# A change to a kernel

A Trainium2 kernel in raw Bass. Each change is traced through the code before it is run; then its result is given, and at the end why.

## The inputs

The reference program's inputs, by name, type and shape:

~~~text
x: float32 [16, 256, 512]
ctx_2048: float32 [16, 256, 512]
L0_attn_Wq: float32 [512, 512]
L0_attn_bq: float32 [512]
L0_attn_Wk: float32 [512, 512]
L0_attn_bk: float32 [512]
L0_attn_Wv: float32 [512, 512]
L0_attn_bv: float32 [512]
L0_attn_Wo: float32 [512, 512]
L0_attn_bo: float32 [512]
L0_attn_slopes: float32 [16]
L0_xattn_ssm_kernel: float32 [32, 512]
L0_xattn_D: float32 [32]
L0_ffn_router_gate: float32 [8, 512]
L0_ffn_expert_gate_up: float32 [8, 512, 512]
L0_ffn_expert_down: float32 [8, 256, 512]
~~~

## The kernel

This version passes the check below. Parts that the changes do not touch are left out, as marked.

~~~python
from contextlib import ExitStack
import concourse.bass as bass
from concourse import mybir
F32 = mybir.dt.float32
F32R = mybir.dt.float32r
BF16 = mybir.dt.bfloat16
I32 = mybir.dt.int32
U32 = mybir.dt.uint32
ALU = mybir.AluOpType
ACT = mybir.ActivationFunctionType
AX_X = mybir.AxisListType.X
P = 128
# ... lines 13 to 17 left out
def wait_apart(engine, semaphore, value, passed):
    engine.wait_ge(semaphore, value)
    engine.sem_inc(passed, 1)
# ... lines 21 to 33 left out
        last = pool.tensor_tensor(out, out, scratch, ALU.mult)
# ... lines 35 to 38 left out
def build_decoder(nc, x, ctx_t, wq_t, bq, wk_t, bk, wv_t, bv, wo_t, bo, slopes,
                  ssm_kernel, ssm_d, router_t, gate_up, down, out):
    B, T, E = x.shape
    H = slopes.shape[0]
    DH = E // H
    TT = T // P
    EC = E // P
    NT = B * TT
    HPC = P // DH
    Q_SCALE = DH ** -0.5
    SH = ssm_kernel.shape[0]
# ... lines 50 to 55 left out
    with ExitStack() as whole:
        def sem(name):
            return whole.enter_context(nc.semaphore(name))
        def sbuf(name, shape, dt=F32, scope=whole):
            return scope.enter_context(nc.sbuf_tensor(name, shape, dt))
        def psum(name, shape, scope):
            return scope.enter_context(nc.psum_tensor(name, shape, F32))
        passed = sem("passed")
# ... lines 64 to 84 left out
        kernel_pad = nc.dram_tensor("kernel_pad", [SH, P + E], F32)
# ... lines 86 to 93 left out
        with ExitStack() as scope:
            def sb(name, shape, dt=F32):
                return sbuf(name, shape, dt, scope)
            WEIGHT_BUFS = 2
            wq, wk, wv = [[sb(f"{name}_{part}", [P, EC, E], F32R) for part in ("hi", "lo")]
                          for name in ("wq", "wk", "wv")]
            xn_t = [sb(f"xn_t_{part}", [P, EC, T], F32R) for part in ("hi", "lo")]
            q_hi, q_lo, k_hi, k_lo = [sb(name, [P, EC, T], F32R) for name in ("q_hi", "q_lo", "k_hi", "k_lo")]
            x_in = [sb(f"x_in{i}", [P, TT, E]) for i in range(2)]
            xn = sb("xn", [P, TT, E])
            x1_stats_of = sb("x1_stats_of", [P, TT, 6])
            x1_moments_of = sb("x1_moments_of", [P, TT, 2])
            stats = sb("stats", [P, TT, 6])
            moments = sb("moments", [P, TT, 2])
            rstd = sb("rstd", [P, TT])
            x_mid = [sb(f"x_mid{i}", [P, TT, E]) for i in range(2)]
# ... lines 110 to 116 stand in the diff
            dist_neg = sb("dist_neg", [P, T + P])
            alibi = [sb(f"alibi{i}", [P, T + P]) for i in range(2)]
            kernel_row = sb("kernel_row", [SH, P + E])
            d_col = sb("d_col", [SH, 1])
            q_stack = sb("q_stack", [3 * DH, HPC, EC, T], F32R)
            k_stack = sb("k_stack", [3 * DH, HPC, EC, T], F32R)
            v = [sb(f"v{i}", [P, TT, E]) for i in range(2)]
# ... lines 124 to 136 left out
            o_norm = sb("o_norm", [P, HPC, T])
            o_t = [sb(f"o_t_{part}", [P, EC, T], F32R) for part in ("hi", "lo")]
# ... lines 139 to 148 left out
            small_load = sem("small_load")
            kernel_store = sem("kernel_store")
# ... lines 151 to 155 left out
            kernel_ready = sem("kernel_ready")
            stats_ready = sem("stats_ready")
            moments_ready = sem("moments_ready")
            rstd_ready = sem("rstd_ready")
            rstd_step = sem("rstd_step")
            xn_ready = sem("xn_ready")
            bias_added = sem("bias_added")
            xt_done = sem("xt_done")
            xt_kept = sem("xt_kept")
            q_done = sem("q_done")
            q_kept = sem("q_kept")
            k_done = sem("k_done")
            k_kept = sem("k_kept")
            v_done = sem("v_done")
            v_kept = sem("v_kept")
            inv_spread = sem("inv_spread")
            inv_kept = sem("inv_kept")
            inv_wide_ready = sem("inv_wide_ready")
            o_hi_kept = sem("o_hi_kept")
            o_lo_kept = sem("o_lo_kept")
            wo_done = sem("wo_done")
            x1_ready = sem("x1_ready")
            x1_stats = sem("x1_stats")
            x1_aggregated = sem("x1_aggregated")
            x1_moments = sem("x1_moments")
            x1_rstd_step = sem("x1_rstd_step")
            scores_ready = sem("scores_ready")
# ... lines 183 to 188 left out
            o_kept = sem("o_kept")
            def after(k, par):
                return (k, 1) if par == 0 else (k + 1, 0)
            def before(k, par):
                return (k, 0) if par == 1 else (k - 1, 1)
            def batch(k, par):
                return k * 2 + par
# ... lines 196 to 215 stand in the diff
                def load_x(k, par):
                    b = batch(k, par)
                    if not (isinstance(k, int) and k == 0):
                        sp.wait_ge(xn_ready, b * TT - TT)
                        sp.wait_ge(bias_added, b * TT - TT)
                    sp.dma_start(x_in[par][:], x_tiles[:, ds(b * TT, TT), :]).then_inc(x_load[par], 16)
                def store_x1(k, par):
                    b = batch(k, par)
                    sp.wait_ge(x1_ready, b * TT + TT)
                    sp.dma_start(x1_tiles[:, ds(b * TT, TT), :], x_mid[par][:]).then_inc(x1_stored[par], 16)
# ... lines 226 to 228 left out
                for src in (wq_t, wk_t, wv_t, wo_t):
                    for half in range(2):
                        if n >= WEIGHT_BUFS:
                            sp.wait_ge(w_ready, n + 1 - WEIGHT_BUFS)
                        if src is wo_t:
                            by_quad = src.rearrange("(c r d) f -> c d r f", c=EC, r=HPC)
                            for c in range(EC):
                                sp.dma_start(w_in[n % WEIGHT_BUFS][c * DH:c * DH + DH, :, :],
                                             by_quad[c][:, 2 * half:2 * half + 2, :]).then_inc(w_load[n % WEIGHT_BUFS], 16)
                        else:
                            sp.dma_start(w_in[n % WEIGHT_BUFS][:],
                                         src.rearrange("(h c p) f -> h p c f", h=2, p=P)[half])\
                                .then_inc(w_load[n % WEIGHT_BUFS], 16)
# ... lines 242 to 257 stand in the diff
                    sp.wait_ge(stack_load[r], B * STACK_LOADS)
                for par in range(2):
                    sp.wait_ge(x1_stored[par], GB // 2 * 16)
# ... lines 261 to 263 left out
                for par in range(2):
                    store_x1(B // 2 - 1, par)
                for par in range(2):
                    sp.wait_ge(x1_stored[par], B // 2 * 16)
                sp.wait_ge(kernel_store, 16)
            @block.gpsimd
            def _(pool):
# ... lines 271 to 275 left out
                pool.memset(kernel_row[:, 0:P], 0.0).then_inc(kernel_ready, 1)
# ... lines 277 to 279 left out
                def rstd_of(k, par):
                    wait_apart(pool, moments_ready, batch(k, par) * TT + TT, passed)
                    reciprocal_sqrt(pool, rstd[:], moments[:, :, 1], var_eps[:, 0:TT], newton[:, 0:TT], rstd_step,
# ... lines 283 to 313 stand in the diff
                    if not is_first(k, par):
                        wait_apart(pool, inv_spread, b * 2, passed)
                    for tt in range(TT):
# ... lines 317 to 332 stand in the diff
                reciprocal_sqrt(pool, all_rstd[:, 0:GT], all_moments[:, 0:GT, 1], var_eps[:, 0:GT], newton[:, 0:GT],
# ... lines 334 to 345 stand in the diff
                                last = pe.transpose(ps_proj[:, half, c * T + tt * P:c * T + tt * P + P],
# ... lines 347 to 356 stand in the diff
                    for e in range(EC):
                        for w_part, x_part in PARTS:
                            last = pe.matmul(ps_proj[:, half, c * T:c * T + T], w[w_part][:, e, f * P:f * P + P],
                                             xn_t[x_part][:, e, :], start=(e == 0 and w_part == x_part == 0),
                                             stop=(e == EC - 1 and w_part == 1))
                    if c == 1:
                        last.then_inc(done, 1)
                def token_rows(rows, w, tt, piece):
                    for e in (2 * piece, 2 * piece + 1):
                        for x_part, w_part in PARTS:
                            last = pe.matmul(ps_proj[:, tt, :], rows[x_part][:, e, tt * P:tt * P + P], w[w_part][:, e, :],
# ... lines 368 to 393 stand in the diff
                def scores(k, par, h):
                    b = batch(k, par)
                    r, c = h // EC, h % EC
                    if c == 0:
                        pe.wait_ge(stack_load[r], b * STACK_LOADS + STACK_LOADS)
                    if not is_first(k, par, h):
                        pe.wait_ge(max_ready, head(k, par, h) - 1)
# ... lines 401 to 403 left out
                    last.then_inc(scores_ready, 1)
                def probs_transposes(k, par, h):
                    pe.wait_ge(probs_ready, head(k, par, h) + 1)
# ... lines 407 to 413 left out
                def pv(k, par, r):
                    b = batch(k, par)
                    if r == 0:
                        pe.wait_ge(v_kept, b * TT + TT)
                    if r % 2 == 0 and not is_first(k, par):
                        pe.wait_ge(o_kept, b * 2 - 1 + r // 2)
                    for parity in range(2):
                        pe.wait_ge(probs_t_kept[parity], b * (H // 2) + (r + 1) * (HPC // 2))
                    for jt in range(TT):
                        for c in range(EC):
                            h = r * EC + c
                            features = slice(HEADS[h] * DH, HEADS[h] * DH + DH)
# ... lines 426 to 498 stand in the diff
                        f = 2 * half + c
                        dve.wait_ge(q_kept, n + (2 + c))
                        dve.scalar_tensor_tensor(q_lo[:, f, :], ps_proj[:, half, c * T:c * T + T], bq_col[:, f:f + 1],
                                                 q_hi[:, f, :], ALU.add, ALU.subtract).then_inc(q_kept, 1)
                def keep_k_lo(k, par, half):
                    n = batch(k, par) * (2 * EC) + half * 4
                    for c in range(2):
                        f = 2 * half + c
# ... lines 507 to 515 stand in the diff
                    dve.tensor_scalar(alibi[h % 2][:], dist_neg[:], slope_scaled[:, HEADS[h]:HEADS[h] + 1], None,
                                      ALU.mult).then_inc(alibi_ready, 1)
                def score_max(k, par, h):
                    g = head(k, par, h)
                    if not is_first(k, par, h):
                        dve.wait_ge(probs_ready, g - 1)
                    dve.wait_ge(alibi_ready, g + 1)
                    wait_apart(dve, scores_ready, g + 1, passed)
# ... lines 524 to 528 left out
                def keep_probs_t(k, par, h):
                    g = head(k, par, h)
                    dve.wait_ge(probs_t_ready, g + 1)
                    if not (is_first(k, par) and h < 2 * EC):
                        dve.wait_ge(pv_ready, quad(k, par, h // EC) - 1)
                    dve.tensor_copy(probs_t[h % (2 * HPC)][:], ps_probs_t[h % 2][:]).then_inc(probs_t_kept[h % 2], 1)
                def invert_sums(k, par):
                    b = batch(k, par)
                    dve.wait_ge(probs_ready, b * H + H)
                    dve.reciprocal(inv_sum[:], row_sum[par][:]).then_inc(inv_ready, 1)
                def normalise_o(k, par):
                    b = batch(k, par)
                    for half in range(2):
                        dve.wait_ge(pv_ready, b * HPC + 2 * half + 2)
                        dve.wait_ge(inv_kept, b * 2 + (half + 1))
# ... lines 544 to 576 stand in the diff
                            score_max(*nxt, 0)
                        if h + 2 < H:
# ... lines 579 to 611 stand in the diff
                def split_lo(n):
                    w, half = halves[n]
# ... lines 614 to 628 stand in the diff
                dve.wait_ge(alibi_step, 2)
                dve.tensor_tensor(dist_neg[:], dist_neg[:], dist[:], ALU.min).then_inc(alibi_step, 1)
                dve.tensor_scalar(slope_scaled[:], slope_row[:], 1 / Q_SCALE, None, ALU.mult).then_inc(alibi_step, 1)
                dve.tensor_tensor(kernel_row[:, P:P + 1], kernel_row[:, P:P + 1], d_col[:],
                                  ALU.add).then_inc(kernel_ready, 2)
                for half in range(2):
                    keep_q_lo(0, 0, half)
                split_lo(4)
# ... lines 637 to 644 stand in the diff
                head_alibi(0, 0, 0)
                head_alibi(0, 0, 1)
                score_max(0, 0, 0)
                dve.wait_ge(free_rows_store, 16)
                steps(dve, step)
                last = (B // 2 - 1, 1)
                if H - 1 in VECTOR_HEADS:
                    keep_probs_t(*last, H - 1)
                invert_sums(*last)
                normalise_o(*last)
# ... lines 655 to 670 stand in the diff
                        for r in range(HPC):
                            act.wait_ge(stack_load[r], batch(k, par) * STACK_LOADS)
                    if half:
                        act.wait_ge(q_kept, batch(k, par) * (2 * EC) + 4)
                    for c in range(2):
                        f = 2 * half + c
                        act.activation(q_hi[:, f, :], ps_proj[:, half, c * T:c * T + T], ACT.Identity,
                                       bias=bq_col[:, f:f + 1]).then_inc(q_kept, 1)
                def keep_k_hi(k, par, half):
                    act.wait_ge(k_done, batch(k, par) * 2 + (half + 1))
                    if half == 0 and not is_first(k, par):
                        for r in range(HPC):
                            act.wait_ge(stack_load[r], batch(k, par) * STACK_LOADS)
                    if half:
                        act.wait_ge(k_kept, batch(k, par) * (2 * EC) + 4)
                    for c in range(2):
                        f = 2 * half + c
                        act.activation(k_hi[:, f, :], ps_proj[:, half, c * T:c * T + T], ACT.Identity,
                                       bias=bk_col[:, f:f + 1]).then_inc(k_kept, 1)
                def exponentials(k, par, h):
# ... lines 691 to 694 left out
                    for tt in range(TT):
                        last = act.activation(probs[h % 2][:, tt, :], neg_scores[h % 2][:, tt, :], ACT.Exp,
                                              bias=neg_max[par][:, h, tt:tt + 1], scale=-1.0,
                                              accum_out=row_sum[par][:, tt, h:h + 1])
                    last.then_inc(probs_ready, 1)
                def keep_probs_t(k, par, h):
                    g = head(k, par, h)
                    act.wait_ge(probs_t_ready, g + 1)
                    if not (is_first(k, par) and h < 2 * EC):
                        act.wait_ge(pv_ready, quad(k, par, h // EC) - 1)
                    act.activation(probs_t[h % (2 * HPC)][:], ps_probs_t[h % 2][:], ACT.Copy).then_inc(probs_t_kept[h % 2], 1)
                def keep_inverses(k, par):
                    for half in range(2):
                        act.wait_ge(inv_spread, batch(k, par) * 2 + (half + 1))
# ... lines 709 to 719 stand in the diff
                            keep_probs_t(*prev, H - 1)
                        if h and h - 1 not in VECTOR_HEADS:
                            keep_probs_t(k, par, h - 1)
                        if h + 1 < H:
# ... lines 724 to 744 stand in the diff
                def split_hi(n):
                    w, half = halves[n]
                    act.wait_ge(w_load[n % WEIGHT_BUFS], n // WEIGHT_BUFS * 16 + (EC * 16 if w is wo else 16))
                    act.activation(w[0][:, 2 * half:2 * half + 2, :], w_in[n % WEIGHT_BUFS][:], ACT.Copy)\
# ... lines 749 to 764 stand in the diff
                act.wait_ge(w_ready, 8)
                act.wait_ge(free_rows_store, 16)
                act.wait_ge(alibi_step, 4)
                steps(act, step)
                if H - 1 not in VECTOR_HEADS:
                    keep_probs_t(B // 2 - 1, 1, H - 1)
                keep_inverses(B // 2 - 1, 1)
# ... lines 772 to 781 left out
            def sb(name, shape, dt=F32):
                return sbuf(name, shape, dt, scope)
# ... lines 784 to 861 left out
                def x_transposes(g, k, par):
                    n = k * 2 + (par + g * GB)
                    pe.wait_ge(c_xn, n * TT + TT)
                    pe.wait_ge(c_xt_kept, n + (1 - 2 + XT_START))
                    for c in range(EC):
                        for tt in range(TT):
                            last = pe.transpose(ps_y[par][:, c, tt * P:tt * P + P], xn_g[par][:, tt, c * P:c * P + P],
                                                ident[:])
                    last.then_inc(c_xt_done, 1)
# ... lines 871 to 920 left out
                def normalise(g, k, par):
                    n = k * 2 + (par + g * GB)
                    dve.wait_ge(c_xt_done, n + (1 - 2 + XT_DONE_START))
                    for tt in range(TT):
                        t = n * TT + tt
                        dve.tensor_scalar(xn_g[par][:, tt, :], row(x_res, t), all_moments[:, ds(t, 1), 0], all_rstd[:, ds(t, 1)],
                                          ALU.subtract, ALU.mult).then_inc(c_xn, 1)
# ... lines 928 to 987 left out
            def sb(name, shape, dt=F32):
                return sbuf(name, shape, dt, scope)
# ... lines 990 to 1539 left out
def kernel(x, ctx_2048, L0_attn_Wq, L0_attn_bq, L0_attn_Wk, L0_attn_bk, L0_attn_Wv, L0_attn_bv,
# ... lines 1541 to 1545 left out
    B, T, E = x.shape
# ... lines 1547 to 1570 left out
~~~

## The check

Each version is built for the chip and then run in the instruction-level simulator with its race detector on. The run must end, and the outputs must be finite and agree with the reference within bounds. A version can fail by a data race, a semaphore race, a deadlock, NaN or inf, wrong values, a read of memory that it has not written, or a refusal by the build. The simulator fills memory that was never written with NaN and refuses most reads of bytes that still belong to an earlier tile.

## Change 1, to the kernel above

~~~diff
--- before.py
+++ after.py
@@ -110,7 +110,7 @@
             wo = [sb(f"wo_{part}", [P, EC, E], F32R) for part in ("hi", "lo")]
             bq_col = sb("bq_col", [P, EC])
             bk_col = sb("bk_col", [P, EC])
-            bv_row = sb("bv_row", [P, E])
+            bv_col = sb("bv_col", [P, HPC])
             bo_row = sb("bo_row", [P, E])
             slope_row = sb("slope_row", [P, H])
             slope_scaled = sb("slope_scaled", [P, H])
@@ -196,20 +196,27 @@
             def head(k, par, h):
                 return k * (2 * H) + (par * H + h)
             HEADS = [c * HPC + r for r in range(HPC) for c in range(EC)]
-            INV_SLOT, NORM_SLOT = 1, 2
-            O_SLOTS, Q_SLOTS, K_SLOTS, V_SLOTS = (4, 5, 5, 6), (7, 8, 8, 9), (9, 10, 10, 11), (12, 13, 14, 15)
-            VECTOR_HEADS = (1, 5, 9, 13)
+            SPREAD_SLOT, NORM_SLOT, O_LO_SLOT = 1, 2, 4
+            Q_SLOTS, K_SLOTS, O_SLOTS, V_SLOTS = (3, 4, 5, 6), (7, 8, 9, 10), (11, 11, 12, 12), (13, 14, 14, 15)
+            X1_SLOTS = (13, 14)
+            BIAS_SLOT, STATS_SLOTS, RSTD_SLOT, XN_SLOTS = 1, (6, 7), 7, (11, 12)
+            VECTOR_HEADS = (2, 6, 15)
             STACK_LOADS = 6 * 16
+            SMALL_LOADS = 10
+            def after_next(k, par):
+                return k + 1, par
             def quad(k, par, r):
                 return batch(k, par) * HPC + r
             def is_first(k, par, h=0):
                 return isinstance(k, int) and k == 0 and par == 0 and h < 2
             def steps(eng, emit):
-                emit(0, 0, False, True)
-                with eng.Fori(0, B // 2 - 1) as k:
-                    emit(k, 1, True, True)
-                    emit(k + 1, 0, True, True)
-                emit(B // 2 - 1, 1, True, False)
+                emit(0, 0, False, True, True)
+                with eng.Fori(0, B // 2 - 2) as k:
+                    emit(k, 1, True, True, True)
+                    emit(k + 1, 0, True, True, True)
+                emit(B // 2 - 2, 1, True, True, True)
+                emit(B // 2 - 1, 0, True, True, False)
+                emit(B // 2 - 1, 1, True, False, False)
             block = scope.enter_context(nc.Block())
             @block.sync
             def _(sp):
@@ -242,16 +249,30 @@
                         n += 1
                 sp.wait_ge(free_row_step, 2)
                 sp.dma_start(row_table.rearrange("(p k) c -> p k c", p=P), free_rows[:]).then_inc(free_rows_store, 16)
-                load_x(1, 0)
-                load_x(1, 1)
-                sp.wait_ge(kernel_ready, 3)
-                sp.dma_start(kernel_pad[:, :], kernel_row[:]).then_inc(kernel_store, 16)
-                with sp.Fori(2, B // 2) as k:
-                    for par in range(2):
-                        store_x1(k - 2, par)
-                        load_x(k, par)
-                for par in range(2):
-                    store_x1(B // 2 - 2, par)
+                def stack(k, par, r, q_part):
+                    wait_apart(sp, q_kept if q_part else k_kept, batch(k, par) * (2 * EC) + 2 * EC, passed)
+                    if not is_first(k, par):
+                        wait_apart(sp, scores_ready, head(k, par, r * EC) + EC - H, passed)
+                    to, parts = (q_stack, (q_hi, q_lo, q_hi)) if q_part else (k_stack, (k_hi, k_hi, k_lo))
+                    for n, part in enumerate(parts):
+                        sp.dma_start(to[n * DH:n * DH + DH, r, :, :].bitcast(F32),
+                                     part[r * DH:r * DH + DH, :, :].bitcast(F32))\
+                            .then_inc(stack_load[r], 16)
+                STACK_ORDER = ((0, True), (1, True), (0, False), (1, False), (2, True), (2, False), (3, True), (3, False))
+                def step(k, par, has_before, has_after, has_after_next):
+                    if has_after_next:
+                        load_x(*after_next(k, par))
+                    if not has_before:
+                        sp.wait_ge(kernel_ready, 3)
+                        sp.dma_start(kernel_pad[:, :], kernel_row[:]).then_inc(kernel_store, 16)
+                    if has_after:
+                        for r, q_part in STACK_ORDER:
+                            stack(*after(k, par), r, q_part)
+                    if has_before and has_after:
+                        store_x1(*before(k, par))
+                for r, q_part in STACK_ORDER:
+                    stack(0, 0, r, q_part)
+                steps(sp, step)
                 sp.wait_ge(v_done, B * TT)
                 sp.wait_ge(bias_added, B * TT)
                 for r in range(HPC):
@@ -283,31 +304,16 @@
                                     batch(k, par) * RSTD_OPS, rstd_ready, passed)
                 def add_output_bias(k, par):
                     b = batch(k, par)
-                    pool.wait_ge(small_load, 16 * 7)
-                    wait_apart(pool, xn_ready, b * TT + TT, passed)
+                    pool.wait_ge(small_load, 16 * SMALL_LOADS)
+                    wait_apart(pool, x_load[par], k * 16 + 16, passed)
                     if not (isinstance(k, int) and k == 0):
                         wait_apart(pool, x1_stored[par], k * 16, passed)
                         wait_apart(pool, x1_stats, b * TT - TT, passed)
                     for tt in range(TT):
                         pool.tensor_tensor(x_mid[par][:, tt, :], x_in[par][:, tt, :], bo_row[:], ALU.add)\
                             .then_inc(bias_added, 1)
-                def stack(k, par, r, q_part):
-                    b = batch(k, par)
-                    wait_apart(pool, q_kept if q_part else k_kept, b * (2 * EC) + 2 * EC, passed)
-                    if not is_first(k, par):
-                        wait_apart(pool, scores_ready, head(k, par, r * EC) + EC - H, passed)
-                    to, parts = (q_stack, (q_hi, q_lo, q_hi)) if q_part else (k_stack, (k_hi, k_hi, k_lo))
-                    for n, part in enumerate(parts):
-                        pool.dma_start(to[n * DH:n * DH + DH, r, :, :], part[r * DH:r * DH + DH, :, :])\
-                            .then_inc(stack_load[r], 16)
-                STACK_ORDER = [(0, True), (1, True), (2, True), (0, False), (1, False), (2, False), (3, True), (3, False)]
-                STACK_SLOTS = (8, 9, 10, 11, 12, 13, 14, 15)
                 rstd_of(0, 0)
                 rstd_of(0, 1)
-                add_output_bias(0, 0)
-                for r in range(HPC):
-                    for q_part in (True, False):
-                        stack(0, 0, r, q_part)
                 def widen_inverses(k, par):
                     b = batch(k, par)
                     wait_apart(pool, inv_ready, b + 1, passed)
@@ -317,16 +323,14 @@
                         last = pool.tensor_copy(inv_wide[:, tt, :].rearrange("p (h d) -> p h d", d=DH),
                                                 inv_sum[:, tt, :].unsqueeze(2).to_broadcast([P, H, DH]))
                     last.then_inc(inv_wide_ready, 1)
-                def step(k, par, has_before, has_after):
+                def step(k, par, has_before, has_after, has_after_next):
                     for i in range(H):
                         if has_before and i == 0:
                             widen_inverses(*before(k, par))
-                        if has_before and has_after and i == 1:
-                            rstd_of(*after(k, par))
-                        if has_after and i == 7:
-                            add_output_bias(*after(k, par))
-                        if has_after and i in STACK_SLOTS:
-                            stack(*after(k, par), *STACK_ORDER[STACK_SLOTS.index(i)])
+                        if i == BIAS_SLOT:
+                            add_output_bias(k, par)
+                        if has_after_next and i == RSTD_SLOT:
+                            rstd_of(*after_next(k, par))
                 steps(pool, step)
                 widen_inverses(B // 2 - 1, 1)
                 pool.wait_ge(x1_moments, GB)
@@ -334,12 +338,12 @@
                                 x1_rstd_step, 0, x1_rstd, passed)
             @block.tensor
             def _(pe):
-                def x_transposes(k, par, bank_read, read):
+                def x_transposes(k, par):
                     b = batch(k, par)
                     pe.wait_ge(xn_ready, b * TT + TT)
                     for half in range(2):
-                        if bank_read is not None:
-                            pe.wait_ge(bank_read, read + half)
+                        if not is_first(k, par):
+                            pe.wait_ge(v_kept, b * TT - TT + half + 1)
                         for c in range(2):
                             for tt in range(TT):
                                 e = 2 * half + c
@@ -347,10 +351,12 @@
                                                     xn[:, tt, e * P:e * P + P], ident[:])
                         last.then_inc(xt_done, 1)
                 PARTS = ((0, 0), (0, 1), (1, 0))
-                def q_or_k(k, par, half, c, w, done):
+                def q_or_k(k, par, half, c, w, done, inverses_read):
                     b = batch(k, par)
                     if c == 0 and w is wq:
                         pe.wait_ge(xt_kept, b * 4 + 4)
+                        if inverses_read:
+                            pe.wait_ge(inv_kept, b * 2 - 4 + half + 1)
                     elif c == 0:
                         pe.wait_ge(q_kept, b * (2 * EC) + (4 * half + 4))
                     f = 2 * half + c
@@ -368,26 +374,34 @@
                                              start=(e == 0 and w_part == x_part == 0),
                                              stop=(e == EC - 1 and x_part == 1))
                     return last
-                def v_rows(k, par, tt, piece):
+                def v_rows(k, par, tt, piece, rows_added):
                     if piece == 0:
                         pe.wait_ge(k_kept, batch(k, par) * (2 * EC) + (4 * tt + 4))
+                        if rows_added:
+                            pe.wait_ge(x1_ready, batch(k, par) * TT - 2 * TT + tt + 1)
                     last = token_rows(xn_t, wv, tt, piece)
                     if piece == 1:
                         last.then_inc(v_done, 1)
-                def spread_inverses(k, par, v_read):
+                def spread_inverses(k, par, used_by):
                     pe.wait_ge(inv_wide_ready, batch(k, par) + 1)
                     for half in range(2):
-                        if v_read is not None:
-                            pe.wait_ge(v_kept, v_read + half)
+                        if used_by == "x":
+                            pe.wait_ge(xt_kept, batch(k, par) * 4 + (2 * 4 + 2 * half + 2))
+                        elif used_by == "v":
+                            pe.wait_ge(v_kept, batch(k, par) * TT + TT + half + 1)
+                        else:
+                            pe.wait_ge(x1_ready, batch(k, par) * TT - TT + half + 1)
                         for c in range(2):
                             r = 2 * half + c
                             for tt in range(TT):
                                 last = pe.transpose(ps_proj[:, half, c * T + tt * P:c * T + tt * P + P],
                                                     inv_wide[:, tt, r * P:r * P + P], ident[:])
                         last.then_inc(inv_spread, 1)
-                def output_rows(k, par, tt, piece):
+                def output_rows(k, par, tt, piece, keys_after):
                     if piece == 0:
-                        pe.wait_ge(o_lo_kept, batch(k, par) * 2 + 2)
+                        pe.wait_ge(o_lo_kept, batch(k, par) * HPC + HPC)
+                        if keys_after:
+                            pe.wait_ge(k_kept, batch(k, par) * (2 * EC) + 4 * EC + (4 * tt + 4))
                     last = token_rows(o_t, wo, tt, piece)
                     if piece == 1:
                         last.then_inc(wo_done, 1)
@@ -426,73 +440,68 @@
                             last = pe.matmul(ps_o[c * DH:c * DH + DH, r, :], v[par][:, jt, features],
                                              probs_t[h % (2 * HPC)][:, jt, :], start=(jt == 0), stop=(jt == TT - 1))
                     last.then_inc(pv_ready, 1)
-                def step(k, par, has_before, has_after):
+                def step(k, par, has_before, has_after, has_after_next):
                     b, prev, nxt = batch(k, par), before(k, par), after(k, par)
                     for h in range(H):
                         if h + 2 < H:
                             scores(k, par, h + 2)
                         elif has_after:
                             scores(*nxt, h + 2 - H)
-                        if has_before and h == INV_SLOT:
-                            spread_inverses(*prev, b * TT + 1)
-                        for n, slot in enumerate(O_SLOTS):
-                            if has_before and h == slot:
-                                output_rows(*prev, n // 2, n % 2)
-                        if has_after and h == O_SLOTS[-1]:
-                            if has_before:
-                                x_transposes(*nxt, x1_ready, b * TT - TT + 1)
-                            else:
-                                x_transposes(*nxt, v_kept, 1)
-                        if has_after:
-                            for n in range(4):
-                                if h == Q_SLOTS[n]:
-                                    q_or_k(*nxt, n // 2, n % 2, wq, q_done)
-                                if h == K_SLOTS[n]:
-                                    q_or_k(*nxt, n // 2, n % 2, wk, k_done)
-                                if h == V_SLOTS[n]:
-                                    v_rows(*nxt, n // 2, n % 2)
+                        if has_after and h == 0:
+                            x_transposes(*nxt)
+                        if has_before and h == SPREAD_SLOT:
+                            spread_inverses(*prev, "x" if has_after else "v")
+                        for n in range(4):
+                            if has_after and h == Q_SLOTS[n]:
+                                q_or_k(*nxt, n // 2, n % 2, wq, q_done, has_before)
+                            if has_after and h == K_SLOTS[n]:
+                                q_or_k(*nxt, n // 2, n % 2, wk, k_done, False)
+                            if has_before and h == O_SLOTS[n]:
+                                output_rows(*prev, n // 2, n % 2, has_after)
+                            if has_after and h == V_SLOTS[n]:
+                                v_rows(*nxt, n // 2, n % 2, has_before)
                         probs_transposes(k, par, h)
                         if h and h % EC == 0:
                             pv(k, par, h // EC - 1)
                         elif h == 0 and has_before:
                             pv(*prev, HPC - 1)
                 pe.wait_ge(consts, 2)
-                x_transposes(0, 0, None, 0)
+                x_transposes(0, 0)
                 for w, done, halves in ((wq, q_done, 2), (wk, k_done, 4)):
                     pe.wait_ge(w_ready, halves)
                     for n in range(4):
-                        q_or_k(0, 0, n // 2, n % 2, w, done)
+                        q_or_k(0, 0, n // 2, n % 2, w, done, False)
                 pe.wait_ge(w_ready, 6)
                 for n in range(4):
-                    v_rows(0, 0, n // 2, n % 2)
+                    v_rows(0, 0, n // 2, n % 2, False)
                 pe.wait_ge(w_ready, 8)
                 scores(0, 0, 0)
                 scores(0, 0, 1)
                 steps(pe, step)
                 pv(B // 2 - 1, 1, HPC - 1)
-                spread_inverses(B // 2 - 1, 1, None)
+                spread_inverses(B // 2 - 1, 1, "rows")
                 for n in range(4):
-                    output_rows(B // 2 - 1, 1, n // 2, n % 2)
+                    output_rows(B // 2 - 1, 1, n // 2, n % 2, False)
             @block.vector
             def _(dve):
-                def token_stats(k, par):
+                def token_stats(k, par, tt):
                     dve.wait_ge(x_load[par], k * 16 + 16)
-                    for tt in range(TT):
-                        dve.bn_stats(stats[:, tt, :], x_in[par][:, tt, :]).then_inc(stats_ready, 1)
-                def token_moments(k, par):
+                    dve.bn_stats(stats[:, tt, :], x_in[par][:, tt, :]).then_inc(stats_ready, 1)
+                    if tt == 0:
+                        return
                     wait_apart(dve, stats_ready, batch(k, par) * TT + TT, passed)
-                    for tt in range(TT):
-                        dve.bn_aggr(moments[:, tt, :], stats[:, tt, :]).then_inc(moments_ready, 1)
+                    for t in range(TT):
+                        dve.bn_aggr(moments[:, t, :], stats[:, t, :]).then_inc(moments_ready, 1)
                 def normalise(k, par, tt):
                     dve.wait_ge(rstd_ready, batch(k, par) + 1)
                     dve.tensor_scalar(xn[:, tt, :], x_in[par][:, tt, :], moments[:, tt, 0:1], rstd[:, tt:tt + 1],
                                       ALU.subtract, ALU.mult).then_inc(xn_ready, 1)
-                def keep_t_lo(k, par, to, kept):
+                def keep_t_lo(k, par):
                     for half in range(2):
-                        dve.wait_ge(kept, batch(k, par) * 4 + (2 * half + 1))
-                        dve.tensor_tensor(to[1][:, 2 * half:2 * half + 2, :],
+                        dve.wait_ge(xt_kept, batch(k, par) * 4 + (2 * half + 1))
+                        dve.tensor_tensor(xn_t[1][:, 2 * half:2 * half + 2, :],
                                           ps_proj[:, half, :].rearrange("p (c t) -> p c t", t=T),
-                                          to[0][:, 2 * half:2 * half + 2, :], ALU.subtract).then_inc(kept, 1)
+                                          xn_t[0][:, 2 * half:2 * half + 2, :], ALU.subtract).then_inc(xt_kept, 1)
                 def keep_q_lo(k, par, half):
                     n = batch(k, par) * (2 * EC) + half * 4
                     for c in range(2):
@@ -507,9 +516,6 @@
                         dve.wait_ge(k_kept, n + (2 + c))
                         dve.scalar_tensor_tensor(k_lo[:, f, :], ps_proj[:, half, c * T:c * T + T], bk_col[:, f:f + 1],
                                                  k_hi[:, f, :], ALU.add, ALU.subtract).then_inc(k_kept, 1)
-                def keep_v(k, par, tt):
-                    dve.wait_ge(v_done, batch(k, par) * TT + (tt + 1))
-                    dve.tensor_tensor(v[par][:, tt, :], ps_proj[:, tt, :], bv_row[:], ALU.add).then_inc(v_kept, 1)
                 def head_alibi(k, par, h):
                     if not is_first(k, par, h):
                         dve.wait_ge(max_ready, head(k, par, h) - 1)
@@ -544,33 +550,30 @@
                         dve.tensor_tensor(o_norm[:, 2 * half:2 * half + 2, :], ps_o[:, 2 * half:2 * half + 2, :],
                                           inv_b[:, 2 * half:2 * half + 2, :], ALU.mult).then_inc(o_kept, 1)
                 def keep_o_lo(k, par):
-                    for half in range(2):
-                        dve.wait_ge(o_hi_kept, batch(k, par) * 2 + (half + 1))
-                        dve.tensor_tensor(o_t[1][:, 2 * half:2 * half + 2, :], o_norm[:, 2 * half:2 * half + 2, :],
-                                          o_t[0][:, 2 * half:2 * half + 2, :], ALU.subtract).then_inc(o_lo_kept, 1)
+                    for r in range(HPC):
+                        dve.wait_ge(o_hi_kept, batch(k, par) * HPC + (r + 1))
+                        dve.scalar_tensor_tensor(o_t[1][:, r, :], o_norm[:, r, :], bv_col[:, r:r + 1], o_t[0][:, r, :],
+                                                 ALU.add, ALU.subtract).then_inc(o_lo_kept, 1)
                 def add_attention(k, par, tt):
                     b = batch(k, par)
                     dve.wait_ge(wo_done, b * TT + (tt + 1))
                     dve.wait_ge(bias_added, b * TT + TT)
                     dve.tensor_tensor(x_mid[par][:, tt, :], ps_proj[:, tt, :], x_mid[par][:, tt, :],
                                       ALU.add).then_inc(x1_ready, 1)
-                def x1_statistics(k, par):
+                def x1_statistics(k, par, tt):
                     b = batch(k, par)
-                    dve.wait_ge(x1_ready, b * TT + TT)
-                    for tt in range(TT):
-                        dve.bn_stats(x1_stats_of[:, tt, :], x_mid[par][:, tt, :]).then_inc(x1_stats, 1)
+                    dve.wait_ge(x1_ready, b * TT + (tt + 1))
+                    dve.bn_stats(x1_stats_of[:, tt, :], x_mid[par][:, tt, :]).then_inc(x1_stats, 1)
+                    if tt == 0:
+                        return
                     wait_apart(dve, x1_stats, b * TT + TT, passed)
-                    for tt in range(TT):
-                        dve.bn_aggr(x1_moments_of[:, tt, :], x1_stats_of[:, tt, :]).then_inc(x1_aggregated, 1)
+                    for t in range(TT):
+                        dve.bn_aggr(x1_moments_of[:, t, :], x1_stats_of[:, t, :]).then_inc(x1_aggregated, 1)
                     dve.wait_ge(x1_aggregated, b * TT + TT)
                     dve.tensor_copy(all_moments[:, ds(b * TT, TT), :], x1_moments_of[:]).then_inc(x1_moments, 1)
-                def step(k, par, has_before, has_after):
+                def step(k, par, has_before, has_after, has_after_next):
                     prev, nxt = before(k, par), after(k, par)
                     for h in range(H):
-                        if h == 0 and has_before and H - 1 in VECTOR_HEADS:
-                            keep_probs_t(*prev, H - 1)
-                        if h and h - 1 in VECTOR_HEADS:
-                            keep_probs_t(k, par, h - 1)
                         if h + 1 < H:
                             score_max(k, par, h + 1)
                         elif has_after:
@@ -579,33 +582,33 @@
                             head_alibi(k, par, h + 2)
                         elif has_after:
                             head_alibi(*nxt, h + 2 - H)
+                        if h == 0 and has_before and H - 1 in VECTOR_HEADS:
+                            keep_probs_t(*prev, H - 1)
+                        if h and h - 1 in VECTOR_HEADS:
+                            keep_probs_t(k, par, h - 1)
                         if has_before and h == 0:
                             invert_sums(*prev)
                         if has_before and h == NORM_SLOT:
                             normalise_o(*prev)
-                        if has_before and h == NORM_SLOT + 1:
+                        if has_before and h == O_LO_SLOT:
                             keep_o_lo(*prev)
-                        if has_before and h in (O_SLOTS[1], O_SLOTS[3]):
-                            add_attention(*prev, O_SLOTS.index(h) // 2)
-                        if has_before and h == O_SLOTS[3] + 1:
-                            x1_statistics(*prev)
-                        if has_after:
-                            if h == 0 and has_before:
-                                token_stats(*nxt)
-                                token_moments(*nxt)
-                            if h in (2, 3):
-                                normalise(*nxt, h - 2)
-                            if h == O_SLOTS[-1]:
-                                keep_t_lo(*nxt, xn_t, xt_kept)
-                            for half in range(2):
-                                if h == Q_SLOTS[2 * half + 1]:
-                                    keep_q_lo(*nxt, half)
-                                if h == K_SLOTS[2 * half + 1]:
-                                    keep_k_lo(*nxt, half)
-                                if h == V_SLOTS[2 * half + 1]:
-                                    keep_v(*nxt, half)
-                token_stats(0, 0)
-                token_moments(0, 0)
+                        if has_after and h == 1:
+                            keep_t_lo(*nxt)
+                        for half in range(2):
+                            if has_before and h == X1_SLOTS[half]:
+                                add_attention(*prev, half)
+                            if has_after and h == Q_SLOTS[2 * half + 1] + 1:
+                                keep_q_lo(*nxt, half)
+                            if has_after and h == K_SLOTS[2 * half + 1] + 1:
+                                keep_k_lo(*nxt, half)
+                            if has_before and h == X1_SLOTS[half]:
+                                x1_statistics(*prev, half)
+                            if has_after_next and h == STATS_SLOTS[half]:
+                                token_stats(*after_next(k, par), half)
+                            if has_after_next and h == XN_SLOTS[half]:
+                                normalise(*after_next(k, par), half)
+                for tt in range(TT):
+                    token_stats(0, 0, tt)
                 for tt in range(TT):
                     normalise(0, 0, tt)
                 halves = [(w, half) for w in (wq, wk, wv, wo) for half in range(2)]
@@ -614,15 +617,17 @@
                     dve.wait_ge(w_hi_ready, n + 1)
                     dve.tensor_tensor(w[1][:, 2 * half:2 * half + 2, :], w_in[n % WEIGHT_BUFS][:],
                                       w[0][:, 2 * half:2 * half + 2, :], ALU.subtract).then_inc(w_ready, 1)
-                token_stats(0, 1)
-                token_moments(0, 1)
+                for tt in range(TT):
+                    token_stats(0, 1, tt)
                 split_lo(0)
                 split_lo(1)
-                keep_t_lo(0, 0, xn_t, xt_kept)
+                keep_t_lo(0, 0)
+                for tt in range(TT):
+                    normalise(0, 1, tt)
                 split_lo(2)
                 split_lo(3)
                 dve.wait_ge(consts, 3)
-                dve.wait_ge(small_load, 16 * 7)
+                dve.wait_ge(small_load, 16 * SMALL_LOADS)
                 dve.tensor_copy(dist[:], dist_i[:]).then_inc(alibi_step, 1)
                 dve.wait_ge(alibi_step, 1)
                 dve.tensor_scalar(dist_neg[:], dist[:], -1.0, None, ALU.mult).then_inc(alibi_step, 1)
@@ -637,8 +642,6 @@
                 split_lo(5)
                 for half in range(2):
                     keep_k_lo(0, 0, half)
-                for tt in range(TT):
-                    keep_v(0, 0, tt)
                 split_lo(6)
                 split_lo(7)
                 dve.wait_ge(alibi_step, 4)
@@ -655,16 +658,19 @@
                 keep_o_lo(*last)
                 for tt in range(TT):
                     add_attention(*last, tt)
-                x1_statistics(*last)
+                    x1_statistics(*last, tt)
             @block.scalar
             def _(act):
-                def keep_t_hi(k, par, to, done, kept):
+                def keep_t_hi(k, par):
                     for half in range(2):
-                        act.wait_ge(done, batch(k, par) * 2 + (half + 1))
+                        act.wait_ge(xt_done, batch(k, par) * 2 + (half + 1))
                         if half:
-                            act.wait_ge(kept, batch(k, par) * 4 + 2)
-                        act.activation(to[0][:, 2 * half:2 * half + 2, :], ps_proj[:, half, :], ACT.Copy)\
-                            .then_inc(kept, 1)
+                            act.wait_ge(xt_kept, batch(k, par) * 4 + 2)
+                        act.activation(xn_t[0][:, 2 * half:2 * half + 2, :], ps_proj[:, half, :], ACT.Copy)\
+                            .then_inc(xt_kept, 1)
+                def keep_v(k, par, tt):
+                    act.wait_ge(v_done, batch(k, par) * TT + (tt + 1))
+                    act.activation(v[par][:, tt, :], ps_proj[:, tt, :], ACT.Copy).then_inc(v_kept, 1)
                 def keep_q_hi(k, par, half):
                     act.wait_ge(q_done, batch(k, par) * 2 + (half + 1))
                     if half == 0 and not is_first(k, par):
@@ -709,11 +715,11 @@
                         act.activation(inv_b[:, 2 * half:2 * half + 2, :], ps_proj[:, half, :], ACT.Copy)\
                             .then_inc(inv_kept, 1)
                 def keep_o_hi(k, par):
-                    for half in range(2):
-                        act.wait_ge(o_kept, batch(k, par) * 2 + (half + 1))
-                        act.activation(o_t[0][:, 2 * half:2 * half + 2, :], o_norm[:, 2 * half:2 * half + 2, :], ACT.Copy)\
+                    for r in range(HPC):
+                        act.wait_ge(o_kept, batch(k, par) * 2 + (r // 2 + 1))
+                        act.activation(o_t[0][:, r, :], o_norm[:, r, :], ACT.Identity, bias=bv_col[:, r:r + 1])\
                             .then_inc(o_hi_kept, 1)
-                def step(k, par, has_before, has_after):
+                def step(k, par, has_before, has_after, has_after_next):
                     prev, nxt = before(k, par), after(k, par)
                     for h in range(H):
                         if h == 0 and has_before and H - 1 not in VECTOR_HEADS:
@@ -724,21 +730,27 @@
                             exponentials(k, par, h + 1)
                         elif has_after:
                             exponentials(*nxt, 0)
-                        if has_before and h == INV_SLOT:
+                        if has_before and h == SPREAD_SLOT:
                             keep_inverses(*prev)
                         if has_before and h == NORM_SLOT:
                             keep_o_hi(*prev)
-                        if has_after and h == O_SLOTS[-1]:
-                            keep_t_hi(*nxt, xn_t, xt_done, xt_kept)
+                        if has_after and h == 0:
+                            keep_t_hi(*nxt)
                         for half in range(2):
+                            if has_after and h == V_SLOTS[2 * half + 1]:
+                                keep_v(*nxt, half)
                             if has_after and h == Q_SLOTS[2 * half + 1]:
                                 keep_q_hi(*nxt, half)
                             if has_after and h == K_SLOTS[2 * half + 1]:
                                 keep_k_hi(*nxt, half)
                 for dst, src in ((bq_col, bq), (bk_col, bk)):
                     act.dma_start(dst[:], src).then_inc(small_load, 16)
-                for dst, src in ((bv_row, bv), (bo_row, bo), (slope_row, slopes)):
+                for dst, src in ((bo_row, bo), (slope_row, slopes)):
                     act.dma_start(dst[:], src.partition_broadcast(P)).then_inc(small_load, 16)
+                by_quad = bv.rearrange("(c r d) -> c d r", c=EC, r=HPC)
+                for c in range(EC):
+                    act.dma_start(bv_col[c * DH:c * DH + DH, :], by_quad[c], allow_slow_non_contiguous=True)\
+                        .then_inc(small_load, 16)
                 act.dma_start(d_col[:], ssm_d.rearrange("(h o) -> h o", o=1)).then_inc(small_load, 16)
                 act.dma_start(kernel_row[:, P:], ssm_kernel).then_inc(small_load, 16)
                 halves = [(w, half) for w in (wq, wk, wv, wo) for half in range(2)]
@@ -749,16 +761,18 @@
                         .then_inc(w_hi_ready, 1)
                 split_hi(0)
                 split_hi(1)
-                keep_t_hi(0, 0, xn_t, xt_done, xt_kept)
+                keep_t_hi(0, 0)
                 split_hi(2)
                 split_hi(3)
-                act.wait_ge(small_load, 16 * 7)
+                act.wait_ge(small_load, 16 * SMALL_LOADS)
                 for half in range(2):
                     keep_q_hi(0, 0, half)
                 split_hi(4)
                 split_hi(5)
                 for half in range(2):
                     keep_k_hi(0, 0, half)
+                for tt in range(TT):
+                    keep_v(0, 0, tt)
                 split_hi(6)
                 split_hi(7)
                 exponentials(0, 0, 0)
~~~

### Trace

1. Hunks in order.
 - `bv_row` becomes `bv_col` [P, HPC].
 - Slot tables, `SMALL_LOADS = 10`, `after_next`, and a `steps` with three tail emits.
 - SP: Q/K stack DMAs come from GpSimd, bitcast to F32; `load_x`, `store_x1` and the kernel store move into `step`.
 - GpSimd: `add_output_bias` at slot 1, `rstd_of` at slot 7.
 - PE: new order on the two `ps_proj` banks: x transposes, inverse spread, Q, K, output rows, V.
 - DVE: statistics and normalise two batches ahead; `keep_v` leaves; `keep_o_lo` per r with bias.
 - ACT: `keep_v` arrives, `keep_o_hi` per r with `bias=bv_col`, bv loads in EC pieces.
 With P = 128, T = 256 (two transposes of P and c*T in a 512-word bank), TT = 2, EC = HPC = 4, H = 16, DH = 32.

2. Does `steps` cover each batch once? emit 0; the loop k = 0..B/2-3 emits 2k+1, 2k+2, so 1..B-4; then B-3, B-2, B-1. `has_after_next` is false for the last two only, so statistics run for 2..B-1 in steps and 0, 1 in the prologue. Stores: steps 1..B-2 store 0..B-3, and the tail `store_x1(B // 2 - 1, par)` stores B-2 and B-1. All counts come out at B.

3. bv. Attention rows sum to one after `inv_b`, so adding bv after normalisation gives the same value. Partition c*DH+d, column r must hold feature (c*HPC+r)*DH+d; `"(c r d) -> c d r"` with `HEADS = c * HPC + r` gives that. Loads: bq, bk, bo, slopes = 4, bv 4, d_col, kernel_row: 10. ACT, DVE and GpSimd each wait for 160 before use, the full sum. `o_hi_kept` moves to 4 per batch: `keep_o_lo` waits b*4+r+1, `output_rows` waits `o_lo_kept` b*4+4. Consistent.

4. Bank handover, middle step b, prev = b-1, nxt = b+1.
 - x_transposes(nxt): `v_kept` (b+1)*2-2+half+1, V of b in that bank has been copied out.
 - spread(prev): `xt_kept` (b-1)*4+8+2*half+2 = (b+1)*4+2 or +4, hi and lo of that bank both read.
 - Q: `inv_kept` (b+1)*2-4+half+1 = (b-1)*2+half+1.
 - K: `q_kept` +4 or +8.
 - output rows: `k_kept` (b-1)*8+16+4*tt+4 = (b+1)*8+4*tt+4.
 - V: `x1_ready` (b+1)*2-4+tt+1 = (b-1)*2+tt+1.
 Each wait is by bank and covers the last reader, so no collision arises in a middle step.

5. Edge steps. Step 0: x_transposes(batch 1) waits `v_kept` 1, 2; there is no spread, Q waits `xt_kept` 8. V of batch 1 has `rows_added` false and waits K. Last step: spread uses "v", (B-2)*2+2+half+1 = the V of B-1. Output rows there wait `o_lo_kept`, which follows `o_kept` and both `inv_kept`. After the loop "rows" waits (B-1)*2-2+half+1, the rows of B-2. All closed.

6. `xn` is one buffer, written two batches ahead. Does normalise(b+2) at slots 11, 12 overwrite what x_transposes(b+1) still reads? DVE passed `keep_t_lo(*nxt)` at slot 1, which waits `xt_kept`, raised by ACT after `xt_done` of each half. In the prologue normalise(0,1) comes after `keep_t_lo(0, 0)`. Ordered.

7. `moments` and `rstd`, also single. `bn_aggr` for b+2 at slot 7 follows normalise(b+1) of the former step on DVE, and that normalise waited `rstd_ready`, so GpSimd's reading of moments is over. GpSimd rewrites `rstd` only after `moments_ready`, raised by a DVE instruction behind those normalises; `wait_apart` on `stats_ready` lies between.

8. `x_in[par]`: load_x(k+1, par) waits `xn_ready` and `bias_added` at (b+2)*2-2 = (b+1)*2, batches 0..b, and so the reader b itself. Batch 2 in step 0 needs `bias_added` 2, from GpSimd slot 1. `add_output_bias` waits `x_load[par]` k*16+16. `x_mid[par]` was last used by b-2: `x1_stored` k*16 and `x1_stats` (b-1)*2 cover store and statistics. The same wait keeps only one store in flight per parity semaphore, so the shared-increment warning on DMA semaphores in the Trainium skill, the page "DMA: Bandwidth & Descriptors", does not bite.

9. Stack DMAs on SP. That same page restricts casts to SWDGE and says a float32r destination always casts; `.bitcast(F32)` on both sides makes it a plain copy, legal on HWDGE. The bits were rounded when ACT and DVE wrote q_hi and q_lo as F32R. Whether the builder tracks rounding through a bitcast DMA: the Trainium skill does not say. Overwrite of `q_stack[:, r]`: `scores_ready` (b+1)*16+4r+4-16 = b*16+4r+4, the four heads of r finished. Overwrite of q_hi: ACT waits `stack_load[r]` at batch*96 for every r, six DMAs of 16 each; q_lo follows through `q_kept`. PE waits all 96 before scores.

10. Deadlock: does SP's order close a cycle? Step b: load_x needs GpSimd slot 1, which needs the store of b-2 issued by SP at the end of step b-1 and DVE slots 13, 14 of that step. Q stacks need DVE slot 7, K stacks DVE slot 11, r = 3 needs scores(15) at PE slot 13. PE slot 14 scores(nxt, 0) needs r = 0 only, ahead of r = 3 in `STACK_ORDER`. The store comes last and needs `x1_ready` from DVE 13, 14. DVE slot 6 needs the load, already issued. No cycle through SP.

11. Slot crossings.
 - ACT slot 0 `keep_t_hi` half 1 needs DVE slot 1 `keep_t_lo` half 0; DVE before it needs scores(2) from PE slot 0 start and exponentials(0), both earlier; keep_probs_t(prev, 15) needs PE slot 15. PE slot 0 pv(prev, 3) needs that copy, DVE slot 0.
 - PE slot 1 spread needs `widen_inverses` after DVE slot 0.
 - DVE slot 2 `normalise_o` needs ACT slot 1 and PE slot 0.
 - PE slot 13 V needs DVE slot 13 `add_attention(0)`, behind score_max(14), whose scores come from PE slot 12. PE slot 14 needs DVE slot 14, behind score_max(15) from PE slot 13 start.
 - ACT slots 14, 15 `keep_v` come after exponentials(15) and exponentials(nxt, 0), so PE's transposes are fed.
 Everything points backwards.

12. Semaphore races. `VECTOR_HEADS = (2, 6, 15)` mixes ACT and DVE increments on `probs_t_kept[h%2]`; the guard for `ps_probs_t[h % 2]` stands at lines 407 to 413, left out, so it cannot be read. `q_kept`: ACT starts a new batch only after `stack_load`, which needs the full count. `xt_kept`: a new `xt_done` follows PE's wait for +4. `v_kept` and `o_hi_kept` now have one engine each.

13. Prologue. ACT `keep_v(0, 0)` comes before split_hi(6); V(0) needs `w_ready` 6, from split_lo(5), before keep_k_lo on DVE, so weights 6 and 7 are not needed. SP's stack(0, 0) follows the weight loads, whose waits reach `w_ready` 6. `v[par]` rewritten at slot 14 follows pv(b-1, 3) through `v_done`. `o_t[0]` rewritten by ACT at slot 2 follows `v_done`, raised by PE behind the output rows; in the tail, through later `probs_t_ready`.

14. Weighing. No printed line yields a failure. The riskiest new access is the HWDGE copy into the F32R stacks, closed by `.bitcast(F32)` for the cast and `scores_ready` for the overwrite; next the early `xn` write, closed by `xt_kept` in `keep_t_lo`. Leftover doubt lies in a builder refusal or the unseen guard. The forecast is a pass.

Verdict before the run: it passes the check (chance of passing: 80 in 100).

### Result

The version passed the check.

## Why change 1 passed

A near version failed with a data race:

~~~text
PsumBankConflict: PSUM bank conflict (core 0): PE WRITE(ps_proj) and the earlier Activation READ(ps_proj) both use PSUM bank 7, partitions 0-31, and nothing orders them: the earlier instruction is Activation instruction #971 and engine PE is only synchronized with Activation instructions through #970.
Prior Instruction I-5696 : ACT Activation wait:S[v_done]>=32 out=[dt.float32@v1_set+512:[[1024, 128], [1, 512]]] in=[dt.float32@ps_proj_set+512:[[1024, 128], [1, 512]], 0, 1, 0] func=ActivationFunctionType.Copy  update:S[v_kept]++1
[cut]
~~~

From that version to this one (the hunks that bear on the fault; 2 others are left out):

~~~diff
--- before.py
+++ after.py
@@ -383,9 +383,11 @@
                     if piece == 1:
                         last.then_inc(v_done, 1)
-                def spread_inverses(k, par, has_after_next):
+                def spread_inverses(k, par, used_by):
                     pe.wait_ge(inv_wide_ready, batch(k, par) + 1)
                     for half in range(2):
-                        if has_after_next:
+                        if used_by == "x":
                             pe.wait_ge(xt_kept, batch(k, par) * 4 + (2 * 4 + 2 * half + 2))
+                        elif used_by == "v":
+                            pe.wait_ge(v_kept, batch(k, par) * TT + TT + half + 1)
                         else:
                             pe.wait_ge(x1_ready, batch(k, par) * TT - TT + half + 1)
@@ -449,5 +451,5 @@
                             x_transposes(*nxt)
                         if has_before and h == SPREAD_SLOT:
-                            spread_inverses(*prev, has_after)
+                            spread_inverses(*prev, "x" if has_after else "v")
                         for n in range(4):
                             if has_after and h == Q_SLOTS[n]:
@@ -478,5 +480,5 @@
                 steps(pe, step)
                 pv(B // 2 - 1, 1, HPC - 1)
-                spread_inverses(B // 2 - 1, 1, False)
+                spread_inverses(B // 2 - 1, 1, "rows")
                 for n in range(4):
                     output_rows(B // 2 - 1, 1, n // 2, n % 2, False)
~~~

The weak place is the handover of the two `ps_proj` banks in the last step, where `has_after` is False. There `x_transposes` and the Q and K products do not run, so the last contents of a bank are the V rows of batch B-1, which ACT reads in `keep_v`.

This version calls `spread_inverses(*prev, "x" if has_after else "v")` and waits for `v_kept` at `batch*TT + TT + half + 1`. The near version's `else` waited for `x1_ready` at `batch*TT - TT + half + 1`, the rows of two batches earlier, which says nothing of that copy.

The message fits. Its ACT copy waits for `v_done` 32, so with TT = 2 it is batch 15, half 1, and B = 16. The new wait gives 14*2 + 2 + 1 + 1 = 32 for that half. PE was synchronized only through #970, one short of #971. The PE writer's line is cut, so the inverse transposes into bank 7 are the likely partner.

The deciding rule is in the message and in the PSUM page of the Trainium skill: two engines may not touch one bank and quadrant unordered. In the old kernel every spread for a batch inside the steps waited on `v_kept` through `b * TT + 1`. The tail call is safe on `x1_ready`, because output rows of batch B-2 were the banks' last use.

The trace in hindsight. The forecast was right. Step 5 decided it: it took the last step by itself and found the spread waiting on "v", (B-2)*2+2+half+1, the V of B-1. Step 4 closed the middle steps. Step 12 left the guard on `ps_probs_t` open because its lines are left out. The pass settles for the checker that guard and step 9's doubt whether the builder accepts the bitcast float32r copies; neither is thereby shown on the chip.

To carry over. When a pipelined step reorders the users of a shared PSUM bank, work out for each peeled first and last step who touched the bank last, and check that the next writer's wait counts that reader.
